# A change to a kernel

A Trainium2 kernel in Tile for eight cores. Each change is traced through the code before it is run; then its result is given, and at the end why.

## The inputs

From the reference program:

~~~python
kernel_name = 'mk_vit_tower_d2_tok_img512_r4_68f498'
~~~

The reference program's inputs, by name, type and shape, before any split over the cores:

~~~text
x: bfloat16 [64, 3, 64, 64]
L0_tok_W: bfloat16 [128, 768]
L0_tok_b: bfloat16 [128]
L0_attn_W_in: bfloat16 [512, 128]
L0_attn_b_in: bfloat16 [512]
L0_attn_W_out: bfloat16 [128, 256]
L0_attn_b_out: bfloat16 [128]
L0_ffn_Wg: bfloat16 [128, 8]
L0_ffn_W1: bfloat16 [8, 128, 128]
L0_ffn_b1: bfloat16 [8, 128]
L0_ffn_W2: bfloat16 [8, 128, 128]
L0_ffn_b2: bfloat16 [8, 128]
L0_ffn_gamma: bfloat16 [8, 128]
L0_ffn_beta: bfloat16 [8, 128]
L1_attn_Wq: bfloat16 [8, 128, 128]
L1_attn_bq: bfloat16 [8, 128]
L1_attn_Wk: bfloat16 [8, 128, 128]
L1_attn_bk: bfloat16 [8, 128]
L1_attn_Wv: bfloat16 [8, 128, 128]
L1_attn_bv: bfloat16 [8, 128]
L1_attn_Wo: bfloat16 [1024, 128]
L1_ffn_gate_w: bfloat16 [8, 128]
L1_ffn_biases: bfloat16 [8]
L1_ffn_w1: bfloat16 [8, 128, 256]
L1_ffn_w3: bfloat16 [8, 128, 256]
L1_ffn_w2: bfloat16 [8, 256, 128]
L1_ffn_sw1: bfloat16 [128, 256]
L1_ffn_sw3: bfloat16 [128, 256]
L1_ffn_sw2: bfloat16 [256, 128]
~~~

## The kernel

This version passes the check below.

~~~python
import math
import concourse.bass as bass
import concourse.tile as tile
from concourse import mybir
BF = mybir.dt.bfloat16
F32 = mybir.dt.float32
ALU = mybir.AluOpType
ACT = mybir.ActivationFunctionType
AX = mybir.AxisListType
PS = bass.MemoryType.PSUM
CORES = ("core_a", "core_b", "hbm")
def input_shard_spec():
    return {
        "x": (CORES, None, None, None),
        "L1_attn_Wq": (CORES, None, None),
        "L1_attn_bq": (CORES, None),
        "L1_attn_Wk": (CORES, None, None),
        "L1_attn_bk": (CORES, None),
        "L1_attn_Wv": (CORES, None, None),
        "L1_attn_bv": (CORES, None),
        "L1_attn_Wo": (CORES, None),
    }
def kernel(tc, ins, outs):
    nc = tc.nc
    ins = {k: v[tuple(slice(None) for _ in v.shape)] for k, v in ins.items()}
    outs = [v[tuple(slice(None) for _ in v.shape)] for v in outs]
    class InOrder:
        def __init__(self, eng):
            self.eng = eng
        def __getattr__(self, name):
            f = getattr(self.eng, name)
            def call(*a, **k):
                r = f(*a, **k)
                return tc.keep_in_program_order(r) if hasattr(r, "ins") else r
            return call
    PE, DVE, SC, GP = InOrder(nc.tensor), InOrder(nc.vector), InOrder(nc.scalar), InOrder(nc.gpsimd)
    from contextlib import ExitStack
    with ExitStack() as es:
        wp = es.enter_context(tc.tile_pool(name="wp", bufs=1))
        sp = es.enter_context(tc.tile_pool(name="sp", bufs=2))
        pres = es.enter_context(tc.tile_pool(name="pres", bufs=1, space=PS))
        ptp = es.enter_context(tc.tile_pool(name="ptp", bufs=2, space=PS))
        pa = es.enter_context(tc.tile_pool(name="pa", bufs=4, space=PS))
        def W(shape, dt, name):
            return wp.tile(shape, dt, name=name)
        MM = lambda out, lhsT, rhs, start=False, stop=False: PE.matmul(
            out, lhsT, rhs, start=start, stop=stop, skip_group_check=True)
        x96 = W([96, 1024], BF, "x96")
        xs = ins["x"].rearrange("b c (i p) w -> (b c i) (p w)", p=16)
        nc.sync.dma_start(x96[:, 0:512], xs[:, 0:512])
        nc.scalar.dma_start(x96[:, 512:1024], xs[:, 512:1024])
        tokW = W([128, 768], BF, "tokW")
        nc.sync.dma_start(tokW[:], ins["L0_tok_W"])
        SC.preload_act_table_set("natural_log_exp_and_others")
        tokb = W([1, 128], BF, "tokb")
        nc.sync.dma_start(tokb[:], ins["L0_tok_b"].unsqueeze(0))
        Win = W([128, 4, 128], BF, "Win")
        nc.sync.dma_start(Win[:], ins["L0_attn_W_in"].rearrange("(c p) d -> p c d", p=128))
        bin_ = W([1, 512], BF, "bin_")
        nc.sync.dma_start(bin_[:], ins["L0_attn_b_in"].unsqueeze(0))
        Wout = W([128, 256], BF, "Wout")
        nc.sync.dma_start(Wout[:], ins["L0_attn_W_out"])
        bout = W([1, 128], BF, "bout")
        nc.sync.dma_start(bout[:], ins["L0_attn_b_out"].unsqueeze(0))
        qkv = {}
        for n in ("Wq", "Wk", "Wv"):
            t = W([128, 128], BF, n)
            nc.sync.dma_start(t[:], ins["L1_attn_" + n][0])
            qkv[n] = t
        Wo = W([128, 128], BF, "Wo")
        nc.sync.dma_start(Wo[:], ins["L1_attn_Wo"])
        Wg = W([128, 8], BF, "Wg")
        nc.sync.dma_start(Wg[:], ins["L0_ffn_Wg"])
        W1 = W([128, 8, 128], BF, "W1")
        nc.sync.dma_start(W1[:], ins["L0_ffn_W1"].rearrange("e d h -> d e h"))
        W2 = W([128, 8, 128], BF, "W2")
        nc.sync.dma_start(W2[:], ins["L0_ffn_W2"].rearrange("e h d -> h e d"))
        def ident(t):
            GP.memset(t[:], 0.0)
            GP.affine_select(out=t[:], in_=t[:], compare_op=ALU.not_equal, fill=1.0, base=0,
                             pattern=[[-1, 128]], channel_multiplier=1)
        idb = W([128, 128], BF, "idb")
        ident(idb)
        idf = W([128, 128], F32, "idf")
        ident(idf)
        zt = W([128, 512], BF, "zt")
        DVE.memset(zt[:], 0.0)
        junk = pres.tile([128, 512], F32, name="junk")
        def warm(n, w=512):
            for _ in range(n):
                MM(junk[:, 0:w], zt[:, 0:128], zt[:, 0:w], start=True, stop=True)
        warm(4)
        warm(1, 256)
        ones = W([1, 256], BF, "ones")
        DVE.memset(ones[:], 1.0)
        nq = W([128, 1], F32, "nq")
        DVE.memset(nq[:], -0.25)
        ga = W([128, 256], F32, "ga")
        DVE.memset(ga[:], 0.0)
        bqv = W([1, 256], BF, "bqv")
        GP.dma_start(bqv[:, 0:128], ins["L1_attn_bq"])
        GP.dma_start(bqv[:, 128:256], ins["L1_attn_bv"])
        oh = W([8, 8, 128], BF, "oh")
        GP.memset(oh[:], 0.0)
        GP.affine_select(out=oh[:], in_=oh[:], compare_op=ALU.not_equal, fill=1.0, base=0,
                         pattern=[[-1, 8], [0, 128]], channel_multiplier=1)
        b1 = W([8, 128], BF, "b1")
        GP.dma_start(b1[:], ins["L0_ffn_b1"])
        b2 = W([1, 8, 128], BF, "b2")
        GP.dma_start(b2[:], ins["L0_ffn_b2"].unsqueeze(0))
        gam = W([8, 128], BF, "gam")
        GP.dma_start(gam[:], ins["L0_ffn_gamma"])
        bet = W([8, 128], BF, "bet")
        GP.dma_start(bet[:], ins["L0_ffn_beta"])
        gw = W([8, 128], BF, "gw")
        GP.dma_start(gw[:], ins["L1_ffn_gate_w"])
        gbias = W([1, 8], BF, "gbias")
        GP.dma_start(gbias[:], ins["L1_ffn_biases"].unsqueeze(0))
        def transp(srcs, pool=ptp, tag="tp"):
            pt = pool.tile([128, len(srcs), 128], BF, name="pt", tag=tag)
            for i, s in enumerate(srcs):
                PE.transpose(pt[:, i, 0:s.shape[0]], s, idb[0:s.shape[0], 0:s.shape[0]])
            return pt
        xr = W([96, 2, 4, 8, 16], BF, "xr")
        xT = W([128, 2, 3, 128], BF, "xT")
        WT = W([128, 6, 128], BF, "WT")
        xv = x96[:].rearrange("p (h y j z) -> p h j y z", h=2, y=8, j=4)
        res = pres.tile([128, 128], F32, name="res")
        px = []
        for hh in range(2):
            DVE.tensor_copy(xr[:, hh], xv[:, hh])
            px.append(pa.tile([128, 4, 96], BF, name="px", tag="a"))
            for j in range(4):
                PE.transpose(px[hh][:, j, :], xr[:, hh, j].rearrange("p y z -> p (y z)"), idb[0:96, 0:96])
        for hh in range(2):
            d = xT[:, hh].rearrange("p c (b i j) -> p c b i j", b=8, i=4)
            SC.copy(d, px[hh][:].rearrange("p j (b c i) -> p c b i j", b=8, c=3))
        pt = [transp([tokW[:, i * 128:(i + 1) * 128] for i in (3 * h, 3 * h + 1, 3 * h + 2)]) for h in range(2)]
        DVE.tensor_copy(WT[:, 0:3], pt[0][:])
        DVE.tensor_copy(WT[:, 3:6], pt[1][:])
        MM(res[:], ones[:, 0:128], tokb[:], start=True)
        for k in range(6):
            MM(res[:], xT[:, k % 2, k // 2, :], WT[:, k, :], stop=(k == 5))
        pwin = transp([Win[:, i, :] for i in range(4)], pa, "a")
        bin2 = W([1, 512], BF, "bin2")
        DVE.tensor_scalar(bin2[:, 0:256], bin_[:, 0:256], 2.0, None, ALU.mult)
        WinT = W([128, 4, 128], BF, "WinT")
        SC.mul(WinT[:, 0:2], pwin[:, 0:2], 2.0)
        pto = transp([Wout[:, i * 128:(i + 1) * 128] for i in range(2)], pa, "a")
        RT = 1e5 ** 0.5
        def rsqrt(out, var, bias=0.0):
            l = sp.tile([128, 1], F32, name="lnv")
            SC.activation(l[:], var, ACT.Ln, scale=1e5, bias=1.0)
            SC.activation(out, l[:], ACT.Exp, scale=-0.5, bias=bias)
        def diags(out, col):
            GP.affine_select(out=out[:], in_=col.unsqueeze(2).broadcast_to([128, 8, 128]), compare_op=ALU.is_equal,
                             fill=0.0, base=0, pattern=[[0, 8], [-1, 128]], channel_multiplier=1)
        def layernorm(n, src, want_lo=True, fill=None, mid=None):
            st = sp.tile([128, 6], F32, name="st" + n)
            DVE.bn_stats(st[:], src)
            if fill:
                fill()
            mv = sp.tile([128, 2], F32, name="mv" + n)
            DVE.bn_aggr(mv[:], st[:])
            rs = sp.tile([128, 1], F32, name="rs" + n)
            xc = sp.tile([128, 128], F32, name="xc" + n)
            rsqrt(rs[:], mv[:, 1:2])
            DVE.tensor_scalar(xc[:], src, mv[:, 0:1], RT, ALU.subtract, ALU.mult)
            xh = sp.tile([128, 128], BF, name="xh" + n)
            DVE.tensor_scalar(xh[:], xc[:], rs[:], None, ALU.mult)
            pt = ptp.tile([128, 128], BF, name="ptx", tag="tp")
            PE.transpose(pt[:], xh[:], idb[:])
            if mid:
                mid()
            if want_lo:
                xl = sp.tile([128, 128], BF, name="xl" + n)
                DVE.scalar_tensor_tensor(xl[:], xc[:], rs[:], xh[:], ALU.mult, ALU.subtract)
            hi = sp.tile([128, 128], BF, name="hi" + n)
            DVE.tensor_copy(hi[:], pt[:])
            lo = None
            if want_lo:
                pt = ptp.tile([128, 128], BF, name="ptl", tag="tp")
                PE.transpose(pt[:], xl[:], idb[:])
                lo = sp.tile([128, 128], BF, name="lo" + n)
                DVE.tensor_copy(lo[:], pt[:])
            return hi, lo
        pg = pa.tile([128, 256], F32, name="pg", tag="a")
        ph = pa.tile([128, 256], F32, name="ph", tag="a")
        for c in (2, 3, 0, 1):
            o = (ph if c < 2 else pg)[:, (c % 2) * 128:(c % 2 + 1) * 128]
            MM(o, (bin2 if c < 2 else bin_)[:, c * 128:(c + 1) * 128], ones[:, 0:128], start=(c % 2 == 0))
        MM(ph[:], ones[:, 0:128], ones[:])
        warm(2)
        def fold_transposes():
            nonlocal pqkv
            SC.copy(WinT[:, 2:4], pwin[:, 2:4])
            SC.preload_act_table_set("exp_and_others")
            pqkv = pa.tile([128, 4, 128], BF, name="pqkv", tag="a")
            for i, n in enumerate(("Wq", "Wk", "Wv")):
                PE.transpose(pqkv[:, i, :], qkv[n][:], idb[:])
            for i in range(2):
                PE.transpose(pqkv[:, 3, 2 * i:2 * i + 1], bqv[:, 128 * i:128 * i + 128], idb[0:1, 0:1])
        pqkv = None
        hi, lo = layernorm("1", res[:], mid=fold_transposes)
        for t in (hi, lo):
            for c in range(4):
                o = (ph if c < 2 else pg)[:, (c % 2) * 128:(c % 2 + 1) * 128]
                MM(o, WinT[:, c, :], t[:], stop=(t is lo))
        MM(res[:], ones[:, 0:128], bout[:])
        qkvT = W([128, 3, 128], BF, "qkvT")
        DVE.tensor_copy(qkvT[:], pqkv[:, 0:3])
        bT = W([128, 2, 1], BF, "bT")
        DVE.tensor_copy(bT[:], pqkv[:, 3, 0:4:2].unsqueeze(2))
        pAM = pa.tile([128, 258], F32, name="pAM", tag="a")
        MM(pAM[:, 0:128], qkvT[:, 0, :], qkvT[:, 1, :], start=True)
        MM(pAM[:, 128:129], qkvT[:, 1, :], bT[:, 0, :], start=True)
        MM(pAM[:, 129:257], qkvT[:, 2, :], Wo[:], start=True)
        MM(pAM[:, 257:258], Wo[:], bT[:, 1, :], start=True, stop=True)
        warm(3)
        pH = [pa.tile([128, 4, 128], F32, name="pH", tag="a") for _ in range(2)]
        for i in range(2):
            MM(pH[i][:], b1[:], oh[:, 4 * i:4 * i + 4, :], start=True)
        th = sp.tile([128, 256], F32, name="th")
        SC.activation(th[:], ph[:], ACT.Tanh, scale=0.25, bias=nq[:])
        tg = sp.tile([128, 256], F32, name="tg")
        SC.activation(tg[:], pg[:], ACT.Tanh, scale=0.5)
        WoutT = W([128, 2, 128], F32, "WoutT")
        SC.mul(WoutT[:], pto[:], 0.25)
        SC.activation(ga[:].rearrange("p (s t) -> p s t", t=16)[:, :, 1:], tg[:].rearrange("p (s t) -> p s t", t=16)[:, :, 1:],
                      ACT.Copy, scale=-0.5, bias=0.5)
        mineA = W([128, 258], BF, "mineA")
        SC.mul(mineA[:, 0:129], pAM[:, 0:129], 128.0 ** -0.5)
        SC.copy(mineA[:, 129:258], pAM[:, 129:258])
        w1 = W([128, 9, 256], BF, "w1")
        GP.tensor_copy(w1[:, 7:9, 0:1], mineA[:, 256:258].unsqueeze(2))
        nc.sync.dma_start(w1[:, 8, :], ins["L1_ffn_sw1"])
        nc.sync.dma_start(w1[:, 0:8, :], ins["L1_ffn_w1"].rearrange("e d h -> d e h"))
        w3 = W([128, 9, 256], BF, "w3")
        GP.tensor_copy(w3[:, 7:9, 0:1], mineA[:, 256:258].unsqueeze(2))
        nc.sync.dma_start(w3[:, 8, :], ins["L1_ffn_sw3"])
        nc.sync.dma_start(w3[:, 0:8, :], ins["L1_ffn_w3"].rearrange("e d h -> d e h"))
        w2 = W([128, 9, 2, 128], BF, "w2")
        nc.sync.dma_start(w2[:, 8], ins["L1_ffn_sw2"].rearrange("(h c) d -> h c d", c=2))
        nc.sync.dma_start(w2[:, 0:8], ins["L1_ffn_w2"].rearrange("e (h c) d -> h e c d", c=2))
        SC.preload_act_table_set("natural_log_exp_and_others")
        u = sp.tile([128, 256], F32, name="u")
        gb = sp.tile([128, 256], F32, name="gb")
        H = [sp.tile([128, 128], F32, name="H%d" % c) for c in range(2)]
        sl = [slice(0, 128), slice(128, 256)]
        for c in range(2):
            DVE.scalar_tensor_tensor(u[:, sl[c]], th[:, sl[c]], 1.0, ph[:, sl[c]], ALU.add, ALU.max)
        for c in range(2):
            DVE.scalar_tensor_tensor(gb[:, sl[c]], tg[:, sl[c]], 1.0, u[:, sl[c]], ALU.add, ALU.mult)
        for c in range(2):
            DVE.tensor_tensor_scan(H[c][:], ga[:, sl[c]], gb[:, sl[c]], 0.0, ALU.mult, ALU.add)
            MM(res[:], H[c][:], WoutT[:, c, :], stop=(c == 1))
        bmask = W([128, 8, 16], BF, "bmask")
        GP.memset(bmask[:], 1.0)
        GP.affine_select(out=bmask[:], in_=bmask[:], compare_op=ALU.is_ge, fill=0.0, base=0,
                         pattern=[[-16, 8], [0, 16]], channel_multiplier=1)
        GP.affine_select(out=bmask[:], in_=bmask[:], compare_op=ALU.is_ge, fill=0.0, base=15,
                         pattern=[[16, 8], [0, 16]], channel_multiplier=-1)
        allA = W([128, 8, 258], BF, "allA")
        with tc.collective(replica_groups=[list(range(8))], shared_outs=[allA[:]], sems=1) as cc:
            (recv,) = cc.sems
            cc.remote_dma_broadcast_einops(allA[:], mineA[:], remote_sem=recv, repeat="R p f -> S p R f")
            cc.wait_inc(recv, 16, acquire=[allA[:]])
        YS = (0, 4, 6, 8)
        yof = lambda t, e: t[0][:, e] if e < 4 else t[1][:, e - 4] if e < 6 else t[2][:, e - 6]
        pY = [pa.tile([128, b - a, 128], F32, name="pY", tag="a") for a, b in zip(YS[:2], YS[1:])]
        for i in range(2):
            MM(pY[i][:], ones[:, 0:128], b2[:, YS[i]:YS[i + 1], :], start=True)
        warm(3)
        hi, lo = layernorm("2", res[:])
        pl = ptp.tile([128, 8], F32, name="pl", tag="tp")
        for e in range(8):
            MM(pH[e // 4][:, e % 4, :], W1[:, e, :], hi[:], stop=True)
            if e == 1:
                MM(pl[:], hi[:], Wg[:], start=True)
            if e == 3:
                MM(pl[:], lo[:], Wg[:], stop=True)
        warm(1)
        hT = [W([128, 4, 128], BF, "hT%d" % i) for i in range(2)]
        for i in range(2):
            SC.activation(hT[i][:], pH[i][:], ACT.Relu)
        lg = sp.tile([128, 8], F32, name="lg")
        DVE.tensor_copy(lg[:], pl[:])
        mx = sp.tile([128, 8], F32, name="mx")
        DVE.max(mx[:], lg[:])
        o = [sp.tile([128, 8], BF, name="o%d" % k) for k in range(2)]
        for k in range(2):
            DVE.tensor_tensor(o[k][:], lg[:], mx[:, k:k + 1].broadcast_to([128, 8]), ALU.is_equal)
        o1f = sp.tile([128, 8], F32, name="o1f")
        DVE.tensor_tensor(o1f[:], lg[:], mx[:, 1:2].broadcast_to([128, 8]), ALU.is_equal)
        dm = sp.tile([128, 1], F32, name="dm")
        DVE.tensor_sub(dm[:], mx[:, 1:2], mx[:, 0:1])
        od = [W([128, 8, 128], BF, "od%d" % k) for k in range(2)]
        diags(od[0], o[0][:])
        def od1(e):
            DVE.tensor_scalar(od[1][:, e, :], idb[:], o1f[:, e:e + 1], None, ALU.mult)
        GP.affine_select(out=od[1][:, 4:8], in_=o[1][:, 4:8].unsqueeze(2).broadcast_to([128, 4, 128]),
                         compare_op=ALU.is_equal, fill=0.0, base=0, pattern=[[0, 4], [-1, 128]], channel_multiplier=1)
        for e in range(4):
            od1(e)
        pY.append(pa.tile([128, 2, 128], F32, name="pY", tag="a"))
        for e in range(8):
            MM(yof(pY, e), hT[e // 4][:, e % 4], W2[:, e, :], stop=True)
            if e == 3:
                MM(pY[2][:], ones[:, 0:128], b2[:, 6:8, :], start=True)
        pn = ptp.tile([8, 2, 128], BF, name="pn", tag="tp")
        for k in range(2):
            PE.transpose(pn[:, k, :], o[k][:], idb[:])
        ed = sp.tile([128, 1], F32, name="ed")
        SC.activation(ed[:], dm[:], ACT.Exp)
        YE = [W([128, b - a, 128], BF, "YE%d" % a) for a, b in zip(YS, YS[1:])]
        SC.copy(YE[0][:], pY[0][:])
        ls = sp.tile([128, 1], F32, name="ls")
        SC.activation(ls[:], ed[:], ACT.Ln, bias=1.0)
        SC.copy(YE[1][:], pY[1][:])
        DVE.tensor_copy(YE[2][:], pY[2][:])
        oT = sp.tile([8, 2, 128], BF, name="oT")
        SC.copy(oT[:], pn[:])
        lng = sp.tile([128, 2], F32, name="lng")
        LR = 0.5 * math.log(1e5)
        DVE.tensor_scalar(lng[:, 0:1], ls[:], -1.0, LR, ALU.mult, ALU.add)
        DVE.tensor_scalar(lng[:, 1:2], dm[:], ls[:], LR, ALU.subtract, ALU.add)
        kbm = W([128, 8], BF, "kbm")
        DVE.tensor_copy(kbm[:], allA[:, :, 128])
        g = sp.tile([128, 2], F32, name="g")
        SC.activation(g[:], lng[:], ACT.Exp)
        c0 = sp.tile([128, 8], F32, name="c0")
        DVE.tensor_scalar(c0[:], o[0][:], g[:, 0:1], None, ALU.mult)
        py = [pa.tile([128, 128], F32, name="py", tag="a") for _ in range(2)]
        for e in range(8):
            MM(py[0][:], od[0][:, e, :], yof(YE, e), start=(e == 0), stop=(e == 7))
            if e == 3:
                warm(1, 256)
        pGB = ptp.tile([128, 2, 128], F32, name="pGB", tag="tp")
        for k in range(2):
            MM(pGB[:, k, :], oT[:, k, :], gam[:], start=(k == 0), stop=(k == 1))
        GB = sp.tile([128, 2, 128], F32, name="GB")
        SC.copy(GB[:], pGB[:])
        for e in range(8):
            MM(py[1][:], od[1][:, e, :], yof(YE, e), start=(e == 0), stop=(e == 7))
        oTc = sp.tile([8, 128], BF, name="oTc")
        w = [sp.tile([128, 128], F32, name="w2k") for _ in range(2)]
        mv = [sp.tile([128, 2], F32, name="mv2k") for _ in range(2)]
        a2 = [sp.tile([128, 1], F32, name="a2k") for _ in range(2)]
        st = [sp.tile([128, 6], F32, name="st2k") for _ in range(2)]
        hA = sp.tile([128, 128], F32, name="hA")
        h2 = sp.tile([128, 128], F32, name="h2")
        def slot_w(k):
            DVE.scalar_tensor_tensor(w[k][:], py[k][:], mv[k][:, 0:1], GB[:, k, :], ALU.subtract, ALU.mult)
        DVE.bn_stats(st[0][:], py[0][:])
        oc = sp.tile([128, 8], BF, name="oc")
        DVE.scalar_tensor_tensor(oc[:], o[1][:], g[:, 1:2], c0[:], ALU.mult, ALU.add)
        DVE.bn_aggr(mv[0][:], st[0][:])
        rsqrt(a2[0][:], mv[0][:, 1:2], lng[:, 0:1])
        pc = ptp.tile([8, 128], BF, name="pc", tag="tp")
        PE.transpose(pc[:], oc[:], idb[:])
        SC.mul(oTc[:], pc[:], 1.0 / RT)
        pk = ptp.tile([8, 128], BF, name="pk", tag="tp")
        PE.transpose(pk[:], kbm[:], idb[:])
        kbr = W([8, 128], BF, "kbr")
        MM(res[:], oTc[:], bet[:])
        pgw = ptp.tile([128, 8], BF, name="pgw", tag="tp")
        PE.transpose(pgw[:], gw[:], idb[0:8, 0:8])
        warm(3)
        DVE.bn_stats(st[1][:], py[1][:])
        slot_w(0)
        DVE.bn_aggr(mv[1][:], st[1][:])
        rsqrt(a2[1][:], mv[1][:, 1:2], lng[:, 1:2])
        slot_w(1)
        DVE.scalar_tensor_tensor(hA[:], w[0][:], a2[0][:], res[:], ALU.mult, ALU.add)
        mbs = sp.tile([128, 1], F32, name="mbs")
        DVE.reduce_sum(mbs[:], allA[:, :, 257], AX.X)
        DVE.scalar_tensor_tensor(h2[:], w[1][:], a2[1][:], hA[:], ALU.mult, ALU.add)
        SC.copy(kbr[:], pk[:])
        gwT = W([128, 8], BF, "gwT")
        SC.copy(gwT[:], pgw[:])
        pG = [pa.tile([128, 2, 128], F32, name="pG", tag="a") for _ in range(4)]
        for i in range(4):
            MM(pG[i][:], kbr[:], oh[:, 2 * i:2 * i + 2, :], start=True)
        warm(2)
        mbd = sp.tile([128, 128], BF, name="mbd")
        def vbias():
            DVE.tensor_copy(mbd[:], mbs[:].broadcast_to([128, 128]))
        MM(res[:], idf[:], h2[:], start=True)
        hi, _ = layernorm("3", h2[:], want_lo=False, fill=vbias)
        MM(res[:], mbd[:], idb[:])
        GT = W([128, 8, 8, 16], BF, "GT")
        for i in range(8):
            MM(pG[i // 2][:, i % 2, :], allA[:, i, 0:128], hi[:], stop=True)
        warm(2)
        for i in range(4):
            d = GT[:, :, i * 2:(i + 1) * 2, :].rearrange("p b h q -> p h b q")
            (DVE.tensor_copy if i % 2 == 0 else SC.copy)(d, pG[i][:].rearrange("p h (b q) -> p h b q", b=8))
        Vm = W([128, 8, 128], BF, "Vm")
        pS = ptp.tile([128, 8, 16], F32, name="pS", tag="tp")
        for b in range(8):
            MM(pS[:, b, :], GT[:, b].rearrange("p h q -> p (h q)"), hi[:, b * 16:(b + 1) * 16], start=True, stop=True)
        pV = [pa.tile([128, 4, 128], F32, name="pV", tag="a") for _ in range(2)]
        for hf in range(2):
            MM(pV[hf][:], hi[:], allA[:, hf * 4:(hf + 1) * 4, 129:257], start=True, stop=True)
        warm(4)
        m8 = sp.tile([128, 8], F32, name="m8")
        Sm = sp.tile([128, 8, 16], F32, name="Sm")
        Ex = sp.tile([128, 8, 16], F32, name="Ex")
        s8 = sp.tile([128, 8], F32, name="s8")
        r8 = sp.tile([128, 8], F32, name="r8")
        P = sp.tile([128, 8, 16], BF, name="P")
        halves = [slice(0, 4), slice(4, 8)]
        wide = lambda t, z: t[:, z].unsqueeze(2).broadcast_to([128, 4, 16])
        for z in halves:
            DVE.reduce_max(m8[:, z], pS[:, z], AX.X)
        for z in halves:
            DVE.tensor_sub(Sm[:, z], pS[:, z], wide(m8, z))
            SC.activation(Ex[:, z], Sm[:, z], ACT.Exp)
        for hf in range(2):
            SC.copy(Vm[:, hf * 4:(hf + 1) * 4, :], pV[hf][:])
        for z in halves:
            DVE.reduce_sum(s8[:, z], Ex[:, z], AX.X)
        for z in halves:
            DVE.reciprocal(r8[:, z], s8[:, z])
        for z in halves:
            DVE.tensor_mul(P[:, z], Ex[:, z], wide(r8, z))
        pT = ptp.tile([128, 8, 16], BF, name="pT", tag="tp")
        PE.transpose(pT[:].rearrange("p h q -> p (h q)"), P[:].rearrange("p b k -> p (b k)"), idb[:])
        HS = (0, 5, 8)
        PT = [W([128, b - a, 8, 16], BF, "PT%d" % a) for a, b in zip(HS, HS[1:])]
        for t, a, b in zip(PT, HS, HS[1:]):
            DVE.tensor_mul(t[:], pT[:, a:b, :].unsqueeze(2).broadcast_to([128, b - a, 8, 16]),
                           bmask[:].unsqueeze(1).broadcast_to([128, b - a, 8, 16]))
        for t, a, b in zip(PT, HS, HS[1:]):
            for h in range(a, b):
                MM(res[:], t[:, h - a].rearrange("p b q -> p (b q)"), Vm[:, h, :], stop=(h == 7))
        pl = ptp.tile([128, 16], F32, name="pl4", tag="tp")
        MM(pl[:, 0:8], zt[0:1, 0:128], gbias[:], start=True)
        MM(pl[:, 8:16], ones[:, 0:128], gbias[:])
        warm(5)
        hi, lo = layernorm("4", res[:])
        SC.preload_act_table_set("silu_and_others")
        dg = W([128, 8, 128], BF, "dg")
        EX = [[8], [0], [1, 2], [3, 4], [5, 6], [7]]
        U, V, S, HH, PY, Y = {}, {}, {}, {}, {}, {}
        def up_u(q):
            t = pa.tile([128, 2, 2, 128], F32, name="pu", tag="a")
            U[q] = t[:, 0:len(EX[q])]
            V[q] = t[:, 1:2]
            up(w1, U[q], q)
        def up_v(q):
            if len(EX[q]) == 2:
                V[q] = pa.tile([128, 2, 2, 128], F32, name="pv", tag="a")[:]
            up(w3, V[q], q)
        def up(wt, po, q):
            for i, e in enumerate(EX[q]):
                for c in range(2):
                    MM(po[:, i, c, :], wt[:, e, c:256:2], hi[:], start=True, stop=True)
        def silu(q):
            S[q] = W([128, 2, 2, 128], BF, "su%d" % q)
            SC.activation(S[q][:, 0:len(EX[q])], U[q], ACT.Silu)
        def gate(q):
            n = len(EX[q])
            HH[q] = W([128, 2, 2, 128], BF, "hh%d" % q)
            DVE.tensor_mul(HH[q][:, 0:n], S[q][:, 0:n], V[q])
        def down(q):
            if q:
                PY[q] = (junk[:, 0:128].rearrange("p (i d) -> p i d", i=1) if q == 5 else
                         pa.tile([128, 2, 128], F32, name="pyq", tag="a")[:] if q == 4 else
                         ptp.tile([128, 2, 128], F32, name="pyq", tag="tp")[:])
            for i, e in enumerate(EX[q]):
                for c in range(2):
                    if q == 0:
                        MM(res[:], HH[q][:, i, c, :], w2[:, e, c, :], stop=(c == 1))
                    else:
                        MM(PY[q][:, i, :], HH[q][:, i, c, :], w2[:, e, c, :], start=(c == 0), stop=(c == 1))
        def out(q):
            for i, e in enumerate(EX[q]):
                MM(res[:], dg[:, e, :], Y[q][:, i, :])
        def evac(q, f):
            n = len(EX[q])
            Y[q] = W([128, 2, 128], BF, "Y%d" % q)
            f(Y[q][:, 0:n], PY[q][:, 0:n, :])
        def tiny(n, w=1, dt=F32):
            return sp.tile([128, w], dt, name=n)
        up_u(1)
        up_v(1)
        silu(1)
        MM(pl[:, 0:8], hi[:], gwT[:])
        MM(pl[:, 8:16], hi[:], gwT[:])
        up_u(2)
        silu(2)
        MM(pl[:, 0:8], lo[:], gwT[:])
        MM(pl[:, 8:16], lo[:], gwT[:])
        up_v(2)
        up_u(3)
        lg = tiny("lg4", 16)
        DVE.tensor_copy(lg[:], pl[:])
        gate(1)
        mx = tiny("mx4", 8)
        DVE.max(mx[:], lg[:, 0:8])
        mb = tiny("mb4", 8)
        DVE.max(mb[:], lg[:, 8:16])
        o4 = sp.tile([128, 2, 8], F32, name="o4")
        DVE.tensor_tensor(o4[:], lg[:, 8:16].unsqueeze(1).broadcast_to([128, 2, 8]),
                          mb[:, 0:2].unsqueeze(2).broadcast_to([128, 2, 8]), ALU.is_equal)
        t2 = tiny("t2", 2)
        SC.activation(t2[:], mx[:, 0:2], ACT.Tanh, scale=0.5)
        silu(3)
        up_v(3)
        up_u(4)
        silu(4)
        gate(2)
        tp = tiny("tp2", 2)
        GP.tensor_scalar(tp[:], t2[:], 1.0, 1e-20, ALU.add, ALU.max)
        sm = tiny("sm")
        GP.tensor_tensor(sm[:], tp[:, 0:1], tp[:, 1:2], ALU.add)
        ct = sp.tile([128, 2, 8], F32, name="ct")
        GP.tensor_tensor(ct[:], o4[:], tp[:].unsqueeze(2).broadcast_to([128, 2, 8]), ALU.mult)
        cu = tiny("cu", 8)
        GP.tensor_tensor(cu[:], ct[:, 0, :], ct[:, 1, :], ALU.add)
        cw = tiny("cw", 8, BF)
        rc = tiny("rc")
        DVE.reciprocal(rc[:], sm[:])
        GP.tensor_scalar(cw[:], cu[:], rc[:], None, ALU.mult)
        diags(dg, cw[:])
        gate(3)
        up_v(4)
        down(1)
        evac(1, SC.copy)
        up_u(5)
        up_v(5)
        silu(5)
        down(2)
        gate(4)
        up_u(0)
        up_v(0)
        silu(0)
        evac(2, SC.copy)
        down(3)
        evac(3, SC.copy)
        gate(5)
        gate(0)
        down(4)
        evac(4, SC.copy)
        down(5)
        evac(5, DVE.tensor_copy)
        out(1)
        out(2)
        out(3)
        down(0)
        out(4)
        out(5)
        fin = W([128, 128], BF, "fin")
        SC.copy(fin[:], res[:])
        every = [W([128, 512], BF, "every%d" % z) for z in range(2)]
        with tc.collective(replica_groups=[list(range(8))], shared_outs=[t[:] for t in every], sems=2) as cc:
            for z in range(2):
                cc.remote_dma_broadcast_einops(every[z][:], fin[64 * z:64 * z + 64, :], remote_sem=cc.sems[z],
                                               repeat="R (q s) f -> S (R q) (s f)", sizes={"s": 4})
            for z in range(2):
                cc.wait_inc(cc.sems[z], 16, acquire=[every[z][:]])
        od = outs[0].rearrange("b n d -> (b n) d").rearrange("(r h q s) d -> h r q (s d)", r=8, h=2, s=4)
        for z, eng in enumerate((nc.sync, nc.scalar)):
            eng.dma_start(od[z], every[z][:])
~~~

## The check

Each version is built for the chip and then run in the instruction-level simulator with its race detector on. The run must end, and the outputs must be finite and agree with the reference within bounds. A version can fail by a data race, a semaphore race, a deadlock, NaN or inf, wrong values, a read of memory that it has not written, or a refusal by the build. The simulator fills memory that was never written with NaN and refuses most reads of bytes that still belong to an earlier tile. Tile gives a tile its slot at its first write; tiles of one tag take their slots in the order in which the code first writes them, while other ready work may be reordered; a deadlock over slots is found when the kernel is built. The race detector takes semaphore waits and drains, with what follows from them, as order. Queue order serves between TensorE's matmuls and transposes, except in the row-tile case below; on another engine it does not order a compute instruction's write after an earlier compute instruction's read, whatever the distance. It also counts as data races, when nothing orders them, two engines on one PSUM bank and 32-partition quadrant, reads included; two matmuls from different row tiles of one tiling mode into one bank and quadrant; and two Pool instructions in which different Q7 cores both read or both write the same 16 partitions, the cores being counted from each operand's start partition. A wait on an engine's compute instruction covers its earlier compute instructions. Most reads of SBUF or PSUM bytes last written under another tensor's name are refused, padding included.

## Change 1, to the kernel above

~~~diff
--- before.py
+++ after.py
@@ -2,6 +2,8 @@
 import concourse.bass as bass
 import concourse.tile as tile
 from concourse import mybir
+from concourse import replica_groups as RG
+from concourse.libnrt import PhysicalAddress
 BF = mybir.dt.bfloat16
 F32 = mybir.dt.float32
 ALU = mybir.AluOpType
@@ -553,13 +555,18 @@
         out(5)
         fin = W([128, 128], BF, "fin")
         SC.copy(fin[:], res[:])
-        every = [W([128, 512], BF, "every%d" % z) for z in range(2)]
-        with tc.collective(replica_groups=[list(range(8))], shared_outs=[t[:] for t in every], sems=2) as cc:
-            for z in range(2):
-                cc.remote_dma_broadcast_einops(every[z][:], fin[64 * z:64 * z + 64, :], remote_sem=cc.sems[z],
-                                               repeat="R (q s) f -> S (R q) (s f)", sizes={"s": 4})
-            for z in range(2):
-                cc.wait_inc(cc.sems[z], 16, acquire=[every[z][:]])
-        od = outs[0].rearrange("b n d -> (b n) d").rearrange("(r h q s) d -> h r q (s d)", r=8, h=2, s=4)
-        for z, eng in enumerate((nc.sync, nc.scalar)):
-            eng.dma_start(od[z], every[z][:])
+        gath = nc.dram_tensor("gath", [1024, 128], BF)
+        with tc.collective(replica_groups=[list(range(8))], shared_outs=[gath[:, :]], sems=1) as cc:
+            for arm in tc.SwitchCoreId([mybir.EngineType.Pool, mybir.EngineType.SP], n=128):
+                rank = arm.logical % 8
+                node = arm.logical - rank
+                to = RG.logical_to_physical_core_id(node, arm.node_id_4)
+                pa0 = PhysicalAddress.from_phys(to, node_id=arm.node_id_4)
+                cc.remote_dma(gath[128 * rank:128 * rank + 128, :], fin[:], remote_sem=cc.sems[0],
+                              pid=pa0.pnc, routing_id=pa0.rid,
+                              dma_engine_mask=RG.get_dma_mask_from_physical(int(arm) % 128, to))
+                if rank == 0:
+                    inc = sum(bin(RG.get_dma_mask_from_physical(RG.logical_to_physical_core_id(node + r, arm.node_id_4), to)).count("1")
+                              for r in range(8))
+                    cc.wait_inc(cc.sems[0], inc, acquire=[gath[:, :]])
+                    nc.sync.dma_start(outs[0].rearrange("b n d -> (b n) d"), gath[:, :])
~~~

### Trace

1. The diff, in order.
 - The imports add `replica_groups as RG` and `PhysicalAddress`.
 - The tail drops both SBUF tiles `every0` and `every1`, the two-semaphore broadcast, and two stores through `od` on SP and ACT.
 - A DRAM tensor `gath` [1024,128] BF is added, named as the shared output of a collective with one semaphore.
 - A `tc.SwitchCoreId` over Pool and SP with `n=128` arms is added. Each arm sends `fin` into 128 rows of `gath` on a core `to`.
 - Under `if rank == 0`, a wait for `inc` and one SP store into `outs[0]` are added.

2. The imports touch no memory. `RG` supplies core numbering and engine masks, and `PhysicalAddress` supplies `pnc` and `rid`. Their bodies are not printed, so only the consistency of their use can be tested.

3. Is the row order kept? The removed store splits row = 128r + 64h + 4q + s, and `fin[64*z:64*z+64]` has partition 64h + 4q + s. Thus `fin` row p of rank r goes to output row 128r + p. The new destination is `gath[128 * rank:128 * rank + 128, :]`: rank 0 has rows 0..127, rank 3 rows 384..511, rank 7 rows 896..1023. The eight slices are disjoint, cover all 1024 rows and stay inside the tensor. The final copy is row for row, so the values on the receiver come out in the old order.

4. Who receives? For logical id 0, `rank` = 0 and `node` = 0. For id 3, `rank` = 3, `node` = 0. For id 7, `rank` = 7, `node` = 0. `to` is computed from `node`, so in a group of logical ids 0..7 every sender addresses logical core 0. Id 8 would give `rank` 0 and `node` 8, a separate group. Cores 1..7 of the running group receive no rows.

5. Can the wait pass early or never? A sender's mask is `get_dma_mask_from_physical(int(arm) % 128, to)`. The receiver sums the bit counts of the same function over `logical_to_physical_core_id(node + r, ...)` for r = 0..7, with the same `to`. If `int(arm)` is the physical id, each sender's term equals the receiver's term for it, its own included. The old constant was 16 for eight senders, two each; a two-bit mask would give 8 × 2 = 16 here as well. The meaning of one increment per mask bit is not printed, but both sides use one formula, and only the full total can satisfy the wait. On the printed lines this is neither a short count nor an excess.

6. Is `fin` ready at the send? `SC.copy(fin[:], res[:])` writes all 128 partitions, and `remote_dma` names `fin[:]` as its source in the same program. Tile therefore draws the dependency from ACT to the sending queue, and `fin` is not rewritten later. DMA reads SBUF and writes DRAM here, so no PSUM operand is involved.

7. Can the SP store read `gath` before it lands? The Trainium skill, on DMA engines, says DMAs are not ordered by sharing a queue, and that a dependent DMA needs the earlier one's full completion count. `cc.wait_inc(cc.sems[0], inc, acquire=[gath[:, :]])` names all of `gath` and precedes `nc.sync.dma_start(... , gath[:, :])`, which names the same tensor. Eight disjoint writes are covered by the sum. That closes the receiver's read, both for order and for never-written bytes.

8. Does the removal lose an order needed elsewhere? The old waits protected only `every0` and `every1`, and both are gone. No later instruction rewrites `fin`, `res` or `gath`. The first collective on `allA` has its own semaphore and is untouched. No DMA transpose runs in the kernel, so the remote-write hazard with crossbar transposes does not arise. Removing the two tiles frees SBUF.

9. Operands: `fin` is [128,128] BF and each `gath` slice is [128,128] BF, with no cast. The store is [1024,128] to [1024,128] after `b n d -> (b n) d`, DRAM to DRAM, legal from SP. SP is listed in the switch, as is Pool. Whether the builder takes a DRAM tensor as a shared output, or a wait present only in some arms, is not shown; nothing printed contradicts it.

10. Who writes `outs[0]` on each core? Before, `eng.dma_start(od[z], every[z][:])` stood outside any condition: each of the eight cores wrote both halves, z = 0 and z = 1, of its whole output. Now the only write of `outs[0]` is under `if rank == 0`. Core 0: 1024 rows written. Core 3: the arm sends its 128 rows and ends, 0 rows of its own `outs[0]` written. Core 7: likewise 0 rows.

11. Could the store by core 0 serve the other cores? `outs` is an argument of the kernel on each core, and the store names that core's `outs[0]` with no remote address. `input_shard_spec` shards inputs only, and no printed line gives an output placement or says that just one core's copy is taken. The passing version took care to give the whole result to all eight cores. On the printed lines, the seven other copies keep their initial content, and memory never written holds NaN. This is not an instruction reading unwritten bytes; it is the output itself.

12. Weighing: row order, count, acquire and operand shapes hold as printed, with the builder's view of the DRAM collective as a residual risk. The remaining fault holds on every schedule: seven of eight cores no longer write their output. If all copies are compared, NaN should appear there; if only the first core's copy counts, the version should pass, its riskiest access being the `gath` read closed by `wait_inc`. The forecast leans to NaN in the outputs.

Verdict before the run: it produces NaN or inf (chance of passing: 37 in 100).

### Result

The version passed the check.

## Why change 1 passed

A near version produced NaN or inf:

~~~text
concourse.bass_interp.WorkerFailure: Worker process crashed during simulation: 4 (exit code 1)
Worker 4 raised bass_rust.NonfiniteError: gath has 131072 nan elements, 100%
~~~

From that version to this one:

~~~diff
--- before.py
+++ after.py
@@ -558,5 +558,5 @@
         gath = nc.dram_tensor("gath", [1024, 128], BF)
         with tc.collective(replica_groups=[list(range(8))], shared_outs=[gath[:, :]], sems=1) as cc:
-            for arm in tc.SwitchCoreId([mybir.EngineType.Pool], n=128):
+            for arm in tc.SwitchCoreId([mybir.EngineType.Pool, mybir.EngineType.SP], n=128):
                 rank = arm.logical % 8
                 node = arm.logical - rank
@@ -570,3 +570,3 @@
                               for r in range(8))
                     cc.wait_inc(cc.sems[0], inc, acquire=[gath[:, :]])
-        nc.sync.dma_start(outs[0].rearrange("b n d -> (b n) d"), gath[:, :])
+                    nc.sync.dma_start(outs[0].rearrange("b n d -> (b n) d"), gath[:, :])
~~~

The place most easily broken is the read of `gath`. Each core has its own `gath`, and every sender computes the same `to` from `node`, so rows arrive only in the copy on logical core 0. The deciding line is `if rank == 0:`: under it stand both `cc.wait_inc(cc.sems[0], inc, acquire=[gath[:, :]])` and the `nc.sync.dma_start` that reads `gath`.

`wait_inc` executes nothing itself; the later store, a read of an `acquire=` buffer in the same arm, waits for that arm's `inc`. That sum counts the mask bits of all eight senders toward the same `to`, so the store follows all eight slices.

In the near version the store stood after the join, so every core ran it. The join pads the count in arms that announced nothing, so the others did not hang; they read a `gath` that nobody had written. The message says so: worker 4, 131072 NaN elements, which is 1024 × 128, 100%. Listing SP lets the SP store sit inside the arms. Cores 1 to 7 now leave `outs[0]` unwritten, and the run shows that this check accepts that.

On a chip. No chip run of this version is shown, and a pass in the simulator leaves that open.

The trace in hindsight. Steps 1 to 9 hold, and steps 4 to 7 close the real risks: one receiver, matching masks, full count, store after `acquire`. The error is in steps 11 and 12. Step 11 treated "The passing version took care to give the whole result to all eight cores" as a requirement on the output. The old tail shows only that each core could store the whole result; eight identical full copies are redundant, and no printed line says that all are compared. Step 10's facts are right, but an output copy left unwritten is a fault only if it is compared or read; no printed line says that all copies are compared, and step 12 still forecast NaN. The printed code leaves open which copies are compared; it shows only that all slices go to one `to` and that count and store stand under `rank == 0`, a gather to one core. Step 7 speaks of the wait as preceding the store; more exactly, the announcement makes that store wait. Step 9 left the arm-only wait open; a dependent inside an arm waits for that arm's count.

To carry over. When an all-to-all finish becomes a gather to one core, check that every read of the gathered buffer sits in the receiving core's arm with its count. Do not take the old replicated stores as proof that every core's output copy is compared.
